# A change to a kernel

A Trainium2 kernel in raw Bass. Each change is traced through the code before it is run; then its result is given, and at the end why.

## The inputs

The reference program's inputs, by name, type and shape:

~~~text
x: float32 [128, 128, 64]
adj: float32 [128, 128, 128]
nodemask: float32 [128, 128]
L0_gnn_W1: float32 [128, 192]
L0_gnn_b1: float32 [192]
L0_gnn_W2: float32 [192, 64]
L0_gnn_b2: float32 [64]
L1_gnn_W0: float32 [64, 128]
L1_gnn_b0: float32 [128]
L1_gnn_W1: float32 [128, 128]
L1_gnn_b1: float32 [128]
L1_gnn_W2: float32 [128, 128]
L1_gnn_b2: float32 [128]
L1_gnn_Wout: float32 [128, 64]
L1_gnn_bout: float32 [64]
L2_gnn_weight: float32 [64, 64]
L2_gnn_bias: float32 [64]
L2_gnn_gamma: float32 [64]
L2_gnn_beta: float32 [64]
L3_gnn_t: float32 []
L3_gnn_W1: float32 [128, 64]
L3_gnn_b1: float32 [64]
L3_gnn_W2: float32 [64, 64]
L3_gnn_b2: float32 [64]
L3_gnn_E1: float32 [128, 64]
L3_gnn_be1: float32 [64]
L3_gnn_E2: float32 [64, 1]
L3_gnn_be2: float32 [1]
~~~

## The kernel

This version passes the check below. Parts that the changes do not touch are left out, as marked.

~~~python
import concourse.bass as bass
from concourse import mybir
from contextlib import ExitStack
F32 = mybir.dt.float32
F16 = mybir.dt.float16
I32 = mybir.dt.int32
ALU = mybir.AluOpType
ACT = mybir.ActivationFunctionType
AX = mybir.AxisListType
def gnn_stack_kernel(nc, a, out):
    B, N, F = a["x"].shape
    H = a["L0_gnn_W2"].shape[0]
    D1 = a["L1_gnn_W0"].shape[1]
    GS = 4
    NG = B // GS
    NI = NG // 2
    SU = 4
    SC = 2 * SU
    SS = 3
    SB = 2
    SW = 256
    MAXR = -(-N // SC)
    MINC = 2
    NC = MAXR - MINC
    MAXC = MAXR
    DIV, SH = 21846, 16
    EPS = 1e-5
    KEY = 257.0
    XC = 512
# ... lines 30 to 32 left out
    with ctx:
        def sb(name, shape, dt=F32):
            return ctx.enter_context(nc.sbuf_tensor(name, shape, dt))
        def sem(name):
            return ctx.enter_context(nc.semaphore(name))
        x = sb("x_all", [N, B * F])
        adjT = sb("adjT_all", [N, B * N])
        ident = sb("ident", [N, N])
        ident16 = sb("ident16", [N, N], F16)
        rankw = sb("rankw", [N, N], F16)
        ones16 = sb("ones16", [N, N], F16)
        ones = sb("ones", [N, N])
        key_i = sb("key_i", [N, MAXC + 1], I32)
        slot_key = sb("slot_key", [N, MAXC + 1])
        before16 = sb("before16", [N, N], F16)
        row_i = sb("row_i", [N, N], I32)
        row16 = sb("row16", [N, N], F16)
        row_slots = sb("row_slots", [N, N], F16)
        cand_i = sb("cand_i", [N, NC], I32)
        cand = sb("cand", [N, NC])
        eps_col = sb("eps_col", [N, 1])
        w1a = sb("w1a", [F, H])
        w1b = sb("w1b", [F, H])
        wac = sb("wac", [F + 1, 2 * H])
        wmax = sb("wmax", [N, 1])
        wmax_all = sb("wmax_all", [N, 1])
        wexp = sb("wexp", [N, 1])
        wscale = sb("wscale", [N, 1])
        unscale = sb("unscale", [N, 1])
# ... lines 62 to 70 left out
        l2w = sb("l2w", [2 * F, 2 * F])
# ... lines 72 to 74 left out
        l3wa = sb("l3wa", [2 * F, 2 * F])
        l3wb = sb("l3wb", [2 * F, 2 * F])
        l3wd = sb("l3wd", [F, F])
        l3b1 = sb("l3b1", [2 * F, 1])
        l3w2 = sb("l3w2", [2 * F, 2 * F])
        l3b2 = sb("l3b2", [N, F])
        nm_in = sb("nm_in", [B, N])
        nm = sb("nm", [N, B])
        rcnt = sb("rcnt", [N, 1])
        cnt_col = sb("cnt_col", [N, 1])
        bn6 = sb("bn6", [N, B, 6])
        var = sb("var", [N, B])
        dif = sb("dif", [N, B])
        msum = sb("msum", [N, B])
        std = sb("std", [N, B])
        rstd = sb("rstd", [N, B])
        nmr = sb("nmr", [N, B])
# ... lines 92 to 132 left out
        hT0 = sb("hT0", [F + 1, 2, GS * N])
# ... lines 134 to 137 left out
        hm2 = sb("hm2", [N, 2, 2 * N])
        hmTa = sb("hmTa", [N, 2, N])
        hmTb = sb("hmTb", [H - N + 1, 2, GS * N])
        SLOT = (1, 2, 4, 5)
# ... lines 142 to 147 left out
        slots = ctx.enter_context(nc.psum_tensor("slot_banks", [N, 4 * 512], F32))
        bank = [slots[:, n * 512:(n + 1) * 512] for n in range(4)]
        bank += [ctx.enter_context(nc.psum_tensor(f"bank{n}", [N, 512], F32)) for n in range(4, 8)]
        adj_v = a["adj"].rearrange("b i j -> i b j")
        x_v = a["x"].rearrange("b n f -> n b f")
        out_v = out.rearrange("b n f -> n b f")
        x3 = x[:, :].rearrange("p (b f) -> p b f", f=F)
        ds = bass.ds
        s_w0 = sem("layer0_weights_loaded")
        s_w = sem("later_weights_loaded")
        s_x = [sem(f"x_loaded{n}") for n in range(4)]
        s_adj = [sem(f"adj_loaded{p}") for p in range(2)]
        s_const = sem("constants_made")
        s_pstep = sem("pool_setup_step")
        s_vstep = sem("vector_setup_step")
        s_wmax = sem("weight_max_ready")
        s_wall = sem("weight_max_spread")
        s_nmT = sem("nodemask_transposed")
        s_nm = sem("nodemask_copied")
        s_cnt = sem("nodemask_counted")
        s_bn = sem("layernorm_stats_made")
        s_lnstep = sem("layernorm_step")
        s_var64 = sem("variances_ready")
        s_std = sem("std_ready")
        s_rstd = sem("rstd_ready")
        s_ln = sem("layernorm_scales_ready")
# ... lines 174 to 177 left out
        loads0 = [
# ... lines 179 to 184 left out
        loads = [
# ... lines 186 to 197 left out
            (l3w2[0:F, 0:F], a["L3_gnn_W2"]), (l3w2[F:2 * F, F:2 * F], a["L3_gnn_W2"]),
            (l3b2[:, :], spread(a["L3_gnn_b2"], F)),
        ]
        ALL_W0 = 16 * len(loads0)
        ALL_W = 16 * len(loads)
# ... lines 203 to 334 stand in the diff
        s_rank = sem("ranks_made")
        s_rs = sem("ranks_copied")
# ... lines 337 to 348 left out
        s_hostT = sem("host_ranks_copied")
        s_rs2 = sem("host_slot_ranks_made")
        s_h = sem("h_normalised")
        s_hTp = sem("h_transposed")
        s_hT = sem("h_transpose_copied")
# ... lines 354 to 376 left out
        def known(v):
            return isinstance(v, int)
        def pe_adj(pe, g, p, use):
            pe.wait_ge(s_adj[p], use * 16 + 16)
            pe.wait_ge(s_hostT, g)
            for q in range(GS):
                last = nc.tensor.transpose(pA3[:, q * N:(q + 1) * N], adj_in[:, p, q * N:(q + 1) * N], ident[:, :])
            last.then_inc(s_adjTp, 1)
        def pe_h(pe, g):
            for q in range(GS):
                last = nc.tensor.transpose(pH[0:F, q * N:(q + 1) * N], h0[:, q * F:(q + 1) * F], ident[:, :])
# ... lines 388 to 395 stand in the diff
            pe.wait_ge(s_mask, g + 1)
            pe.wait_ge(s_host, g)
            for q in range(GS):
                last = nc.tensor.matmul(pSmall[:, q:q + 1], mask[:, p, q * N:(q + 1) * N], ones16[:, 0:1],
                                        start=True, stop=True)
            last.then_inc(s_dc, 1)
# ... lines 402 to 405 left out
        def pe_first_rows(pe, g):
            pe.wait_ge(s_n, g + 1)
            nc.tensor.matmul(pSmall[:, 0:GS], before16[:, :], pieces[:, :], start=True, stop=True).then_inc(s_st, 1)
# ... lines 409 to 414 left out
        def pe_host_ranks(pe, g, p):
# ... lines 416 to 420 left out
            for q in range(GS):
                cols = slice(q * N, (q + 1) * N)
                nc.tensor.matmul(pA3[:, cols], rankT[:, cols], host[:, p, cols], start=False, stop=(q == GS - 1))
            for q in range(GS):
                cols = slice(q * N, (q + 1) * N)
                last = nc.tensor.matmul(pH[:, cols], host[:, p, cols], ident16[:, :], start=True, stop=True)
            last.then_inc(s_hr, 1)
        def pe_ac(pe, b, g, p, q):
            pe.wait_ge(s_hT, g + 1)
            pe.wait_ge(s_hi, b)
            if not (known(b) and b < 4):
                pe.wait_ge(s_hmT, b - 3)
            nc.tensor.matmul(pAC[:, 0:2 * H], hT0[:, p, q * N:(q + 1) * N], wac[:, :], start=True, stop=True)\
              .then_inc(s_AC, 1)
        def pe_transpose_sum(pe, b, g, p, q):
            pe.wait_ge(s_hm, b + 1)
            pe.wait_ge(s_hostT, g + 1)
# ... lines 438 to 449 left out
            nc.tensor.matmul(pT[:, N:2 * N], hm2[:, q % 2, N:2 * N], part, start=False, stop=True).then_inc(s_T, 1)
# ... lines 451 to 532 left out
        def act_adj(act, g, p):
            act.wait_ge(s_adjTp, g + 1)
            nc.scalar.activation(adjT[:, ds(g * (GS * N), GS * N)], pA3[:, :], ACT.Copy)
            nc.scalar.activation(sgn[:, :], pA3[:, :], ACT.Sign).then_inc(s_sg, 1)
            act.wait_ge(s_sg, g + 1)
            nc.scalar.activation(mask[:, p, :], sgn[:, :], ACT.Relu).then_inc(s_mask, 1)
# ... lines 539 to 541 left out
        def act_h(act, g):
            act.wait_ge(s_hTp, g)
            for q in range(GS):
                last = nc.scalar.activation(h0[:, q * F:(q + 1) * F], x[:, ds((g * GS + q) * F, F)], ACT.Relu,
                                            bias=nmr[:, ds(g * GS + q, 1)], scale=rstd[:, ds(g * GS + q, 1)])
            last.then_inc(s_h, 1)
        def act_rank(act, g, p, first, count):
            act.wait_ge(s_rank, g + 1)
            for t in range(first, first + count):
                last = nc.scalar.activation(rs[:, p, :, t, :], pA3[:, :].rearrange("p (q j) -> p q j", q=GS),
                                            ACT.Copy, bias=-float(t))
            if first + count == SC:
                last.then_inc(s_rs, 1)
        def act_rank_nodes(act, g):
            act.wait_ge(s_rkT, g + 1)
            act.wait_ge(s_first, g + 1)
            for q in range(GS):
                cols = slice(q * N, (q + 1) * N)
                last = nc.scalar.activation(rankT[:, cols], pA3[:, cols], ACT.Identity, bias=shift[:, q:q + 1])
            last.then_inc(s_rankT, 1)
        def act_host_ranks(act, g, p):
            act.wait_ge(s_hr, g + 1)
            nc.scalar.activation(ranks2, pA3[:, :], ACT.Copy)
            nc.scalar.activation(hostT[:, p, :], pH[:, :], ACT.Copy, scale=-1.0).then_inc(s_hostT, 1)
        def act_host_slots(act, g, p):
            act.wait_ge(s_hostT, g + 1)
            for t in range(SS):
                last = nc.scalar.activation(rs2[:, p, :, t, :], ranks2.rearrange("p (q j) -> p q j", q=GS),
                                            ACT.Copy, bias=-float(t))
            last.then_inc(s_rs2, 1)
        def act_degrees(act, g, p, updates):
            act.wait_ge(s_rank, g + 1)
            if updates is not None:
                act.wait_ge(s_W2, updates)
            nc.scalar.activation(hmTb[F:F + 1, p, :], pDeg[F:F + 1, :], ACT.Copy).then_inc(s_deg, 1)
# ... lines 577 to 603 left out
        def act_sum(act, b, p, q):
            act.wait_ge(s_T, b + 1)
            nc.scalar.activation(hmTa[:, q % 2, :], pT[:, 0:N], ACT.Copy, scale=unscale[:, 0:1])
            nc.scalar.activation(hmTb[0:H - N, p, q * N:(q + 1) * N], pT[0:H - N, N:2 * N], ACT.Copy,
                                 scale=unscale[0:H - N, 0:1]).then_inc(s_hmT, 1)
# ... lines 609 to 679 left out
        def dve_difference(dve, pos, old):
            at, at_old = (dve.snap(r, min_val=0, max_val=CH) for r in (pos, old))
            nc.vector.tensor_tensor(onediff[:, ds(at, CH)], onehot[:, ds(at, CH)], onehot[:, ds(at_old, CH)],
                                    ALU.subtract).then_inc(s_D, 1)
        def dve_half(k, q):
            sums = acc[:, q, :].rearrange("p (t h) -> p t h", t=SU)
            nc.vector.scalar_tensor_tensor(out=sums, in0=unit((q + k) % 2, 0, SU), scalar=0.0, in1=sums,
                                           op0=ALU.min, op1=ALU.add).then_inc(s_free[k], 1)
        def dve_slots(dve, b, g, u, q, regs, halfway, middle, beside, summed, late):
# ... lines 689 to 705 left out
            if not (known(b) and b == B - 1):
                g1, p1, q1 = group_of(b, g, u, q, -1)
# ... lines 708 to 724 left out
        def dve_update(dve, b):
# ... lines 726 to 728 left out
            nc.vector.tensor_tensor(xb, pU, xb, ALU.add).then_inc(s_x0, 1)
# ... lines 730 to 736 left out
        def pool_sum(pool, b, g, q, total, first):
# ... lines 738 to 747 left out
            nc.gpsimd.tensor_tensor(acc[:, q, 0:2 * H], acc[:, q, 0:2 * H], acc[:, q, 2 * H:4 * H], ALU.add)
            shared = acc2[:, q % 2, :]
            nc.gpsimd.tensor_tensor(shared[:, 0:H], shared[:, 0:H], shared[:, H:2 * H], ALU.add).then_inc(s_half, 1)
            pool.wait_ge(s_half, b + 1)
            nc.gpsimd.tensor_tensor(hm2[:, q % 2, 0:H], shared[:, 0:H], shared[:, 2 * H:3 * H], ALU.add).then_inc(s_hm, 1)
# ... lines 753 to 758 stand in the diff
                        load_adj(sp, 2 * i + p, p)
            @block.tensor
            def _(pe):
                regs = [pe.alloc_register(f"pe_{r}")
                        for r in ("own_chunk", "own_chunk_before", "onehot_place", "difference")]
# ... lines 764 to 780 stand in the diff
                            pe_ac(pe, b + 2, *group_of(b, g, u, q, -2))
                    def halfway():
                        if nxt is not None:
                            if q == 0:
                                pe_adj(pe, nxt, p, use)
                            if q == 1:
                                pe.wait_ge(s_h, nxt + 1)
# ... lines 788 to 796 left out
                    def between():
                        if not (known(b) and b < 1):
                            pe_transpose_sum(pe, b - 1, *group_of(b, g, u, q, 1))
                        if nxt is not None:
                            if q == 0:
                                if not (known(b) and b < 2):
                                    pe.wait_ge(s_x0, b - 1)
                                pe_degrees(pe, nxt, p)
# ... lines 805 to 809 left out
                pe_transpose_sum(pe, B - 1, NG - 1, 1, 3)
                pe_update(pe, B - 2, NG - 1, 1, 2)
# ... lines 812 to 829 stand in the diff
                        act_seed(act, b, q)
                    if q == 0 and not (known(g) and g == 0):
                        act_host_slots(act, g, u)
                    if not (known(b) and b + 2 >= B):
                        act_ac(act, b + 2, (q + 2) % GS)
                    if nxt is not None and q == 0:
                        act_adj(act, nxt, p)
                    if not (known(b) and b + 1 >= B):
                        act_pads(act, b + 1, *group_of(b, g, u, q, -1))
                    if nxt is not None:
                        if q == 1:
                            act_hT(act, nxt, p)
                            act_rank(act, nxt, p, 0, SC // 2)
                        if q == 2:
                            act_rank(act, nxt, p, SC // 2, SC // 2)
# ... lines 845 to 850 stand in the diff
                        act_sum(act, b - 1, *group_of(b, g, u, q, 1)[1:])
                    if nxt is not None and q == 3:
                        act_host_ranks(act, nxt, p)
                all_iterations(act, step)
                act_shared(act, B - 1, 3)
# ... lines 856 to 877 stand in the diff
                    def halfway():
                        if not (known(b) and b < 2):
# ... lines 880 to 899 left out
                    def late():
                        if nxt is not None:
                            if q == 0:
                                dve_rows(dve, nxt)
                            if q == 1:
# ... lines 905 to 910 stand in the diff
                    dve_update(dve, b)
                    dve_updated_stats(dve, b)
                dve.wait_ge(s_x0, B)
# ... lines 914 to 919 stand in the diff
                pool_low(pool, 0, 0)
                pool_low(pool, 1, 1)
                def step(b, g, u, q, nxt, p, use):
                    if not (known(b) and b + 2 >= B):
                        pool_low(pool, b + 2, (q + 2) % GS)
                    pool_sum(pool, b, g, q, total, first)
                all_iterations(pool, step)
# ... lines 927 to 936 left out
        def norm_h1(u, b, q):
            ins = nc.scalar.activation(h1[:, u, q, 0:F], x[:, ds((b + q) * F, F)], ACT.Relu,
                                       bias=nmr[:, ds(b + q, 1)], scale=rstd[:, ds(b + q, 1)])
            if q == GS - 1:
                ins.then_inc(s_hn1[u], 1)
        def l1_bank(u, st):
            return bank[4 * u + (2 if st == ST - 1 else st % 2)]
        def norm_graph(s_done, u, b, q, last):
            ins = nc.scalar.activation(hn[:, u, SLOT[q] * F:(SLOT[q] + 1) * F], x[:, ds((b + q) * F, F)], ACT.Relu,
                                       bias=nmr[:, ds(b + q, 1)], scale=rstd[:, ds(b + q, 1)])
            if last:
                ins.then_inc(s_done, 1)
        def grp(u, i):
            return 2 * i + u
        with nc.Block() as block:
            @block.tensor
            def _(pe):
# ... lines 954 to 956 left out
                pe.wait_ge(s_w, ALL_W)
                pe.wait_ge(s_one, 1)
                with pe.Fori(0, NI) as i:
                    for st in range(ST):
                        for u in range(2):
# ... lines 962 to 969 left out
                            for q in range(GS if st != 1 else 0):
                                cols = slice(q * N, (q + 1) * N)
# ... lines 972 to 977 left out
                                elif st in (2, 4):
                                    w = l1w1 if st == 2 else l1w2
                                    last = nc.tensor.matmul(ps[:, cols], hid[:, u, cols], w[:, :], start=True, stop=True)
                                else:
                                    last = nc.tensor.matmul(ps[:, q * F:(q + 1) * F], hid[:, u, cols], l1wo[:, :],
                                                            start=True, stop=True)
# ... lines 984 to 991 stand in the diff
                def group_pair(i, more):
                    for st in range(ST):
                        for u in range(2):
                            ps = l1_bank(u, st)
                            if st in (0, 1, 3, 5):
                                act.wait_ge(s_p1[u], ST * i + st + 1)
                            if st == 0:
                                nc.scalar.activation(aggT[:, u, :], ps[0:F + 1, :], ACT.Copy).then_inc(s_c1[u], 1)
                            elif st in (1, 3, 5):
                                nc.scalar.activation(hid[:, u, :], ps[:, :], ACT.Relu).then_inc(s_c1[u], 1)
                            elif more:
                                for q in {2: (0,), 4: (1,), 6: (2, 3)}[st]:
                                    norm_h1(u, GS * grp(u, i + 1), q)
                with act.Fori(0, NI - 1) as i:
                    group_pair(i, True)
                group_pair(NI - 1, False)
            @block.gpsimd
            def _(pool):
                g = nc.gpsimd
                g.memset(h1[:, :, :, F:F + 1], 1.0).then_inc(s_one, 1)
                g.memset(hn[:, :, :], 0.0)
                with pool.Fori(0, NI) as i:
                    for u in range(2):
                        pool.wait_ge(s_p1[u], ST * i + ST - 1)
                        adj_g = adjT[:, ds(grp(u, i) * GS * N, GS * N)].rearrange("p (q j) -> p q j", q=GS)
                        g.tensor_tensor(adj_g, adj_g, ident[:, :].unsqueeze(1).broadcast_to([N, GS, N]), ALU.add)
# ... lines 1018 to 1024 stand in the diff
                def pair_stats(i, first, count):
                    for e in range(first, first + count):
                        last = stats(2 * GS * i + e)
                    return last
                def group_pair(i, before):
                    for st in (2, 4):
                        for u in range(2):
                            dve.wait_ge(s_p1[u], ST * i + st + 1)
                            bias = l1b1 if st == 2 else l1b2
                            nc.vector.tensor_tensor(
                                msg[:, u, :].rearrange("p (q d) -> p q d", q=GS),
                                l1_bank(u, st)[:, :].rearrange("p (q d) -> p q d", q=GS),
                                bias[:, :].unsqueeze(1).broadcast_to([N, GS, D1]), ALU.add).then_inc(s_c1[u], 1)
# ... lines 1038 to 1050 left out
                    for u in range(2):
                        dve.wait_ge(s_c1[u], ST * i + ST)
                        nc.vector.tensor_tensor(up3[u], up3[u],
                                                nm[:, ds(GS * grp(u, i), GS)].unsqueeze(2).broadcast_to([N, GS, F]),
                                                ALU.mult).then_inc(s_t1[u], 1)
                    for u in range(2):
                        xg = x[:, ds(GS * grp(u, i) * F, GS * F)]
                        dve.wait_ge(s_t1[u], 2 * i + 1)
                        nc.vector.tensor_tensor(xg, xg, upd[:, u, :], ALU.add).then_inc(s_t1[u], 1)
# ... lines 1060 to 1084 left out
        with nc.Block() as block:
            @block.tensor
            def _(pe):
# ... lines 1088 to 1109 left out
                            neighbours(*ahead)
                        product(i, u)
                neighbours(0, 0)
# ... lines 1113 to 1120 stand in the diff
                with act.Fori(0, NI - 1) as i:
                    for u in range(2):
                        act.wait_ge(s_agg2[u], i + 1)
                        for q in range(GS):
                            norm_graph(s_hn2[u], u, GS * grp(u, i + 1), q, q == GS - 1)
            @block.vector
# ... lines 1127 to 1133 stand in the diff
                def write_y(i, u):
                    b0 = GS * grp(u, i)
                    dve.wait_ge(s_lin2[u], i + 1)
                    v.tensor_tensor(y[:, ds(b0 * F, GS * F)].rearrange("p (q f) -> p q f", q=GS),
                                    bank[4 * u + 1][:, 0:GS * F].rearrange("p (q f) -> p q f", q=GS),
                                    l2b[:, :].unsqueeze(1).broadcast_to([N, GS, F]), ALU.add).then_inc(s_y2[u], 1)
# ... lines 1140 to 1158 left out
                m0, q0, m1, q1 = (bn6[:, :, k] for k in (1, 2, 4, 5))
# ... lines 1160 to 1162 left out
                v.tensor_tensor(var[:, :], q0, q1, ALU.add).then_inc(s_sq, 1)
                dve.wait_ge(s_sq, 2)
                v.tensor_tensor(dif[:, :], dif[:, :], msum[:, :], ALU.add).then_inc(s_sq, 1)
                dve.wait_ge(s_sq, 3)
                v.scalar_tensor_tensor(out=ss[:, :], in0=dif[:, :], scalar=F / 2.0, in1=var[:, :],
                                       op0=ALU.mult, op1=ALU.add).then_inc(s_sq, 1)
# ... lines 1169 to 1197 left out
        def normalise(eng, ops, k):
            with eng.Fori(0, NXC // 2) as n:
                c = 2 * n + k
                ops.tensor_tensor(g3(yc(c)), g3(yc(c)), per_graph(ss, c), ALU.mult).then_inc(s_y[k], 1)
        def centre(eng, ops, k):
            with eng.Fori(0, NXC // 2) as n:
                c = 2 * n + k
                ops.tensor_tensor(g3(yc(c)), g3(yc(c)), per_feature(stat[:, 1, :]), ALU.subtract).then_inc(s_d[k], 1)
        with nc.Block() as block:
            @block.tensor
            def _(pe):
                for c in range(NXC):
                    pe.wait_ge(s_y[c % 2], c // 2 + 1)
                    last = nc.tensor.matmul(bank[0][0:GX, :], nm[:, c * GX:(c + 1) * GX], y[:, c * XC:(c + 1) * XC],
                                            start=(c == 0), stop=(c == NXC - 1))
                last.then_inc(s_ms, 1)
                pe.wait_ge(s_blk, 1)
                nc.tensor.matmul(bank[1][:, :], ones[0:GX, :], blk, start=True, stop=True).then_inc(s_tot, 1)
                for c in range(NXC):
                    pe.wait_ge(s_dq, c + 1)
                    nc.tensor.matmul(bank[2][0:GX, :], nm[:, c * GX:(c + 1) * GX], tmp[:, 2 + c % 2, :],
                                     start=(c == 0), stop=(c == NXC - 1)).then_inc(s_dms, 1)
                pe.wait_ge(s_blk, 2)
                nc.tensor.matmul(bank[3][:, :], ones[0:GX, :], blk, start=True, stop=True).then_inc(s_tot, 1)
            @block.vector
            def _(dve):
                v = nc.vector
                steps = [0]
                def settled(ins):
                    steps[0] += 1
                    ins.then_inc(s_vb, 1)
                    dve.wait_ge(s_vb, steps[0])
# ... lines 1230 to 1235 left out
                v.tensor_tensor(blk, bank[0][0:GX, :], block_mask, ALU.mult).then_inc(s_blk, 1)
                dve.wait_ge(s_tot, 1)
                settled(v.tensor_reduce(stat[:, 0, :], bank[1][:, :].rearrange("p (g f) -> p f g", f=F), AX.X, ALU.add))
                v.tensor_scalar(stat[:, 1, :], stat[:, 0, :], rcnt[:, :], None, ALU.mult).then_inc(s_mean, 1)
# ... lines 1240 to 1242 left out
                v.tensor_tensor(blk, bank[2][0:GX, :], block_mask, ALU.mult).then_inc(s_blk, 1)
# ... lines 1244 to 1249 left out
                def scale(c):
                    v.tensor_tensor(g3(yc(c)), g3(yc(c)), per_feature(stat[:, 5, :]), ALU.mult).then_inc(s_ya, 1)
# ... lines 1252 to 1258 left out
                for c in range(NXC):
                    if c + AHEAD < NXC:
                        scale(c + AHEAD)
                    if c % 2 == 0:
                        dve.wait_ge(s_yc, c + 1)
                        v.tensor_tensor(xc(c), xc(c), yc(c), ALU.add).then_inc(s_xn[0], 1)
                    if c >= 1:
# ... lines 1266 to 1272 stand in the diff
                for c in range(NXC):
                    act.wait_ge(s_d[c % 2], c // 2 + 1)
                    if c >= 2:
                        act.wait_ge(s_dms, c - 1)
                    act.activation(tmp[:, 2 + c % 2, :], yc(c), ACT.Square).then_inc(s_dq, 1)
                act.wait_ge(s_vb, 5)
                act.activation(stat[:, 4, :], stat[:, 3, :], ACT.Sqrt, bias=eps_col[:, 0:1]).then_inc(s_var, 1)
                for c in range(NXC):
                    act.wait_ge(s_yb, c + 1)
                    for b in range(c * GX, (c + 1) * GX):
# ... lines 1283 to 1289 stand in the diff
                g.memset(block_mask, 1.0).then_inc(s_cutmask, 1)
                pool.wait_ge(s_cutmask, 1)
                g.affine_select(out=block_mask, in_=block_mask, compare_op=ALU.is_ge, fill=0.0,
                                base=0, pattern=[[1, XC]], channel_multiplier=-F).then_inc(s_cutmask, 1)
                pool.wait_ge(s_cutmask, 2)
                g.affine_select(out=block_mask, in_=block_mask, compare_op=ALU.is_ge, fill=0.0,
                                base=F - 1, pattern=[[-1, XC]], channel_multiplier=F).then_inc(s_cutmask, 1)
# ... lines 1297 to 1300 left out
                def shift_chunk(c):
                    pool.wait_ge(s_ya, c + 1)
                    g.tensor_tensor(g3(yc(c)), g3(yc(c)), per_feature(beta[:, :]), ALU.add).then_inc(s_yb, 1)
                for c in range(AHEAD):
                    shift_chunk(c)
                for c in range(NXC):
                    if c + AHEAD < NXC:
                        shift_chunk(c + AHEAD)
                    if c % 2 == 1:
                        pool.wait_ge(s_yc, c + 1)
                        g.tensor_tensor(xc(c), xc(c), yc(c), ALU.add).then_inc(s_xn[1], 1)
# ... lines 1312 to 1320 left out
        with nc.Block() as block:
            @block.tensor
            def _(pe):
# ... lines 1324 to 1358 left out
                pairs(pe, pair)
                product(NI - 1, 1)
# ... lines 1361 to 1367 stand in the diff
                def pair(i, more):
                    for u in range(2):
                        if more:
                            act.wait_ge(s_agg3[u], i + 1)
                            for q in range(GS):
                                norm_graph(s_hn3[u], u, GS * grp(u, i + 1), q, q == GS - 1)
                        act.wait_ge(s_lin3[u], i + 1)
                        nc.scalar.activation(hid[:, u, 0:2 * N], bank[4 * u + 1][:, 0:2 * N], ACT.Tanh,
                                             bias=l3b1[:, 0:1]).then_inc(s_tanh[u], 1)
                with act.Fori(0, NI - 1) as i:
                    pair(i, True)
                pair(NI - 1, False)
            @block.vector
            def _(dve):
                v = nc.vector
                def copy_sums(i, u):
                    dve.wait_ge(s_agg3[u], i + 1)
                    v.tensor_copy(msg[:, u, :], bank[4 * u][:, :]).then_inc(s_aggs3[u], 1)
                def update(i, u):
                    if not (known(i) and i == 0):
                        dve.wait_ge(s_out[u], 16 * i)
                    v.tensor_tensor(upd[:, u, :].rearrange("p (q f) -> p q f", q=GS),
                                    x[:, ds(GS * grp(u, i) * F, GS * F)].rearrange("p (q f) -> p q f", q=GS),
                                    l3b2[:, :].unsqueeze(1).broadcast_to([N, GS, F]), ALU.add).then_inc(s_xb[u], 1)
# ... lines 1392 to 1406 left out
            def _(sp):
                with sp.Fori(0, NI) as i:
                    for u in range(2):
                        sp.wait_ge(s_new[u], i + 1)
                        sp.dma_start(out_v[:, ds(GS * grp(u, i), GS), :],
                                     upd[:, u, :].rearrange("p (q f) -> p q f", q=GS)).then_inc(s_out[u], 16)
                for u in range(2):
                    sp.wait_ge(s_out[u], 16 * NI)
# ... lines 1415 to 1435 left out
~~~

## The check

Each version is built for the chip and then run in the instruction-level simulator with its race detector on. The run must end, and the outputs must be finite and agree with the reference within bounds. A version can fail by a data race, a semaphore race, a deadlock, NaN or inf, wrong values, a read of memory that it has not written, or a refusal by the build. The simulator fills memory that was never written with NaN and refuses most reads of bytes that still belong to an earlier tile.

## Change 1, to the kernel above

~~~diff
--- before.py
+++ after.py
@@ -203,132 +203,35 @@
         def load_adj(eng, g, p):
             eng.dma_start(adj_in[:, p, :].rearrange("i (b j) -> i b j", j=N), adj_v[:, ds(GS * g, GS), :])\
                .then_inc(s_adj[p], 16)
-        def layernorm_std(act, n):
+        every = slice(0, B)
+        halves = (slice(0, B // 2), slice(B // 2, B))
+        def layernorm_std(act, n, cols=every):
             act.wait_ge(s_var64, n)
-            nc.scalar.activation(std[:, :], var[:, :], ACT.Sqrt, bias=eps_col[:, 0:1], scale=1.0 / F)\
+            nc.scalar.activation(std[:, cols], var[:, cols], ACT.Sqrt, bias=eps_col[:, 0:1], scale=1.0 / F)\
               .then_inc(s_std, 1)
-        def layernorm_scales(dve, n):
+        def layernorm_var(dve, n, cols=every):
             v = nc.vector
-            m0, q0, m1, q1 = (bn6[:, :, k] for k in (1, 2, 4, 5))
-            v.tensor_tensor(msum[:, :], m0, m1, ALU.add)
-            v.tensor_tensor(dif[:, :], m0, m1, ALU.subtract)
-            v.tensor_tensor(var[:, :], q0, q1, ALU.add).then_inc(s_lnstep, 1)
+            m0, q0, m1, q1 = (bn6[:, cols, k] for k in (1, 2, 4, 5))
+            v.tensor_tensor(msum[:, cols], m0, m1, ALU.add)
+            v.tensor_tensor(dif[:, cols], m0, m1, ALU.subtract)
+            v.tensor_tensor(var[:, cols], q0, q1, ALU.add).then_inc(s_lnstep, 1)
             dve.wait_ge(s_lnstep, 2 * n - 1)
-            v.scalar_tensor_tensor(out=dif[:, :], in0=dif[:, :], scalar=F / 4.0, in1=dif[:, :],
+            v.scalar_tensor_tensor(out=dif[:, cols], in0=dif[:, cols], scalar=F / 4.0, in1=dif[:, cols],
                                    op0=ALU.mult, op1=ALU.mult).then_inc(s_lnstep, 1)
             dve.wait_ge(s_lnstep, 2 * n)
-            v.tensor_tensor(var[:, :], var[:, :], dif[:, :], ALU.add).then_inc(s_var64, 1)
+            v.tensor_tensor(var[:, cols], var[:, cols], dif[:, cols], ALU.add).then_inc(s_var64, 1)
+        def layernorm_rstd(dve, n, cols=every):
+            v = nc.vector
             dve.wait_ge(s_std, n)
-            v.reciprocal(rstd[:, :], std[:, :]).then_inc(s_rstd, 1)
+            v.reciprocal(rstd[:, cols], std[:, cols]).then_inc(s_rstd, 1)
             dve.wait_ge(s_rstd, n)
-            v.scalar_tensor_tensor(out=nmr[:, :], in0=msum[:, :], scalar=-0.5, in1=rstd[:, :],
+            v.scalar_tensor_tensor(out=nmr[:, cols], in0=msum[:, cols], scalar=-0.5, in1=rstd[:, cols],
                                    op0=ALU.mult, op1=ALU.mult).then_inc(s_ln, 1)
+        def layernorm_scales(dve, n):
+            layernorm_var(dve, n)
+            layernorm_rstd(dve, n)
         def stats(b):
             return nc.vector.bn_stats(bn6[:, ds(b, 1), :].rearrange("p a t -> p (a t)"), x[:, ds(b * F, F)])
-        with nc.Block() as block:
-            @block.sync
-            def _(sp):
-                load_adj(sp, 0, 0)
-                for n in range(4):
-                    sp.dma_start(x3[:, 32 * n:32 * n + 32, :], x_v[:, 32 * n:32 * n + 32, :]).then_inc(s_x[n], 16)
-                load_adj(sp, 1, 1)
-                for dst, src in loads:
-                    sp.dma_start(dst, src).then_inc(s_w, 16)
-            @block.gpsimd
-            def _(pool):
-                g = nc.gpsimd
-                g.memset(ident[:, :], 0.0)
-                g.memset(ident16[:, :], 0.0)
-                g.memset(before16[:, :], 1.0)
-                g.memset(rankw[:, :], 1.0).then_inc(s_pstep, 1)
-                pool.wait_ge(s_pstep, 1)
-                for m in (ident, ident16):
-                    g.affine_select(out=m[:, :], in_=m[:, :], compare_op=ALU.not_equal, fill=1.0,
-                                    base=0, pattern=[[-1, N]], channel_multiplier=1)
-                g.affine_select(out=before16[:, :], in_=before16[:, :], compare_op=ALU.is_gt, fill=0.0,
-                                base=0, pattern=[[1, N]], channel_multiplier=-1)
-                g.affine_select(out=rankw[:, :], in_=rankw[:, :], compare_op=ALU.is_ge, fill=0.0,
-                                base=0, pattern=[[1, N]], channel_multiplier=-1).then_inc(s_pstep, 1)
-                pool.wait_ge(s_pstep, 2)
-                g.affine_select(out=rankw[:, :], in_=rankw[:, :], compare_op=ALU.not_equal, fill=KEY,
-                                base=0, pattern=[[-1, N]], channel_multiplier=1)
-                g.memset(ones16[:, :], 1.0)
-                g.memset(hm2[:, :, H:2 * N], 0.0)
-                g.memset(ones[:, :], 1.0)
-                g.memset(eps_col[:, :], EPS)
-                g.iota(row_i[:, :], pattern=[[1, N]], base=0, channel_multiplier=0)
-                g.iota(cand_i[:, :], pattern=[[1, NC]], base=MINC, channel_multiplier=0)
-                g.iota(key_i[:, :], pattern=[[SC, MAXC + 1]], base=int(KEY), channel_multiplier=0)\
-                 .then_inc(s_const, 1)
-                pool.wait_ge(s_wmax, 1)
-                g.partition_all_reduce(wmax_all[:, :], wmax[:, :], N, bass.bass_isa.ReduceOp.max)\
-                 .then_inc(s_wall, 1)
-            @block.scalar
-            def _(act):
-                for dst, src in loads0:
-                    act.dma_start(dst, src).then_inc(s_w0, 16)
-                act.wait_ge(s_const, 1)
-                layernorm_std(act, 1)
-            @block.tensor
-            def _(pe):
-                pe.wait_ge(s_const, 1)
-                pe.wait_ge(s_w0, ALL_W0)
-                nc.tensor.transpose(bank[0][:, 0:N], nm_in[:, :], ident[:, :]).then_inc(s_nmT, 1)
-                pe.wait_ge(s_nm, 1)
-                nc.tensor.matmul(bank[1][:, 0:B], ones[:, :], nm[:, :], start=True, stop=True).then_inc(s_cnt, 1)
-            @block.vector
-            def _(dve):
-                v = nc.vector
-                steps = [0]
-                def settled(ins):
-                    steps[0] += 1
-                    ins.then_inc(s_vstep, 1)
-                    dve.wait_ge(s_vstep, steps[0])
-                v.memset(wmax[:, :], 0.0)
-                v.memset(row_slots[:, :], 0.0)
-                v.memset(hT0[F:F + 1, :, :], 1.0)
-                for m in (l3wa, l3w2):
-                    v.memset(m[0:F, F:2 * F], 0.0)
-                    v.memset(m[F:2 * F, 0:F], 0.0)
-                for m in (l2w, l3wb):
-                    v.memset(m[0:F, 0:F], 0.0)
-                    v.memset(m[F:2 * F, F:2 * F], 0.0)
-                v.memset(wac[F:F + 1, H:2 * H], 0.0)
-                def x_stats(n):
-                    dve.wait_ge(s_x[n], 16)
-                    for b in range(n * B // 4, (n + 1) * B // 4):
-                        last = stats(b)
-                    last.then_inc(s_bn, 1)
-                x_stats(0)
-                x_stats(1)
-                dve.wait_ge(s_w0, ALL_W0)
-                settled(v.tensor_tensor(wac[0:F, 0:H], w1a[:, :], w1b[:, :], ALU.add))
-                v.tensor_copy(wac[0:F, H:2 * H], w1b[:, :])
-                settled(v.tensor_scalar(wac[:, 0:H], wac[:, 0:H], -1.0, None, ALU.mult))
-                v.tensor_reduce(wmax[0:F + 1, :], wac[:, :], AX.X, ALU.max, apply_absolute_value=True)\
-                 .then_inc(s_wmax, 1)
-                x_stats(2)
-                dve.wait_ge(s_nmT, 1)
-                v.tensor_copy(nm[:, :], bank[0][:, 0:B]).then_inc(s_nm, 1)
-                dve.wait_ge(s_cnt, 1)
-                settled(v.tensor_reduce(cnt_col[:, :], bank[1][:, 0:B], AX.X, ALU.add))
-                v.reciprocal(rcnt[:, :], cnt_col[:, :])
-                dve.wait_ge(s_wall, 1)
-                settled(v.tensor_scalar(wmax_all[:, :], wmax_all[:, :], 2.0 ** -60, None, ALU.max))
-                settled(v.tensor_scalar(wexp[:, :].bitcast(I32), wmax_all[:, :].bitcast(I32), 0x7F800000, None,
-                                        ALU.bitwise_and))
-                v.tensor_scalar(unscale[:, :], wexp[:, :], -(2.0 ** -8), None, ALU.mult)
-                settled(v.reciprocal(wscale[:, :], wexp[:, :]))
-                settled(v.tensor_scalar(wscale[:, :], wscale[:, :], 2.0 ** 8, None, ALU.mult))
-                settled(v.tensor_scalar(wac[:, :], wac[:, :], wscale[0:F + 1, :], None, ALU.mult))
-                dve.wait_ge(s_const, 1)
-                v.tensor_copy(slot_key[:, :], key_i[:, :])
-                v.tensor_copy(row16[:, :], row_i[:, :])
-                v.tensor_scalar(row_slots[0:1, :], row_i[0:1, :], -float(SS), None, ALU.mult)
-                v.tensor_scalar(cand[:, :], cand_i[:, :], float(SC), None, ALU.mult)
-                x_stats(3)
-                dve.wait_ge(s_bn, 4)
-                layernorm_scales(dve, 1)
         s_adjTp = sem("adj_transposed")
         s_sg = sem("sign_made")
         s_mask = sem("mask_made")
@@ -388,8 +291,6 @@
             last.then_inc(s_hTp, 1)
         def pe_rank(pe, g, p):
             pe.wait_ge(s_mask, g + 1)
-            if known(g) and g == 0:
-                pe.wait_ge(s_hT, 1)
             nc.tensor.matmul(pA3[:, :], rankw[:, :], mask[:, p, :], start=True, stop=True)
             nc.tensor.matmul(pDeg[:, :], ones16[:, :], mask[:, p, :], start=True, stop=True).then_inc(s_rank, 1)
         def pe_degrees(pe, g, p):
@@ -753,6 +654,12 @@
         with nc.Block() as block:
             @block.sync
             def _(sp):
+                load_adj(sp, 0, 0)
+                for n in range(4):
+                    sp.dma_start(x3[:, 32 * n:32 * n + 32, :], x_v[:, 32 * n:32 * n + 32, :]).then_inc(s_x[n], 16)
+                load_adj(sp, 1, 1)
+                for dst, src in loads:
+                    sp.dma_start(dst, src).then_inc(s_w, 16)
                 with sp.Fori(1, NI) as i:
                     for p in range(2):
                         sp.wait_ge(s_adjTp, 2 * i + p - 1)
@@ -764,17 +671,23 @@
                 pe.reg_mov(regs[0], 0)
                 pe.reg_mov(regs[2], 0)
                 pe.reg_mov(regs[3], 0)
-                pe.wait_ge(s_h, 1)
+                pe.wait_ge(s_const, 1)
                 pe_adj(pe, 0, 0, 0)
-                pe_h(pe, 0)
+                pe_degrees(pe, 0, 0)
                 pe_rank(pe, 0, 0)
-                pe_degrees(pe, 0, 0)
-                pe_ac(pe, 0, 0, 0, 0)
                 pe_sum_rows(pe, 0)
-                pe_ac(pe, 1, 0, 0, 1)
+                pe.wait_ge(s_w0, ALL_W0)
+                nc.tensor.transpose(bank[0][:, 0:N], nm_in[:, :], ident[:, :]).then_inc(s_nmT, 1)
                 pe_first_rows(pe, 0)
                 pe_rank_nodes(pe, 0, 0)
+                pe.wait_ge(s_nm, 1)
+                nc.tensor.matmul(bank[1][:, 0:B], ones[:, :], nm[:, :], start=True, stop=True).then_inc(s_cnt, 1)
                 pe_host_ranks(pe, 0, 0)
+                pe.wait_ge(s_h, 1)
+                pe.wait_ge(s_hostT, 1)
+                pe_h(pe, 0)
+                pe_ac(pe, 0, 0, 0, 0)
+                pe_ac(pe, 1, 0, 0, 1)
                 def step(b, g, u, q, nxt, p, use):
                     def first_done():
                         if not (known(b) and b + 2 >= B):
@@ -812,18 +725,24 @@
                 pe_update(pe, B - 1, NG - 1, 1, 3)
             @block.scalar
             def _(act):
+                for dst, src in loads0:
+                    act.dma_start(dst, src).then_inc(s_w0, 16)
+                act.wait_ge(s_const, 1)
+                nc.scalar.activation(std[:, 0:1], eps_col[:, 0:1], ACT.Sqrt)
+                act_adj(act, 0, 0)
+                act_rank(act, 0, 0, 0, SC)
+                act_degrees(act, 0, 0, None)
+                act_rank_nodes(act, 0)
+                act_host_ranks(act, 0, 0)
+                act_host_slots(act, 0, 0)
+                layernorm_std(act, 1, halves[0])
+                act.wait_ge(s_ln, 1)
                 act_h(act, 0)
-                act_adj(act, 0, 0)
                 act_hT(act, 0, 0)
                 act_h(act, 1)
-                act_rank(act, 0, 0, 0, SC)
-                act_degrees(act, 0, 0, None)
                 act_ac(act, 0, 0)
                 act_ac(act, 1, 1)
                 act_pads(act, 0, 0, 0, 0)
-                act_rank_nodes(act, 0)
-                act_host_ranks(act, 0, 0)
-                act_host_slots(act, 0, 0)
                 def step(b, g, u, q, nxt, p, use):
                     if not (known(b) and b == 0):
                         act_shared(act, b - 1, (q + 3) % GS)
@@ -845,6 +764,10 @@
                             act_degrees(act, nxt, p, None if known(nxt) and nxt < 2 else GS * nxt - GS)
                         if q == 3:
                             act_rank_nodes(act, nxt)
+                    if known(b) and b == 0:
+                        layernorm_std(act, 2, halves[1])
+                    if known(b) and b == GS - 1:
+                        act.wait_ge(s_ln, 2)
                     if q == 3 and not (known(g) and g + 2 >= NG):
                         act_h(act, g + 2)
                     if not (known(b) and b < 1):
@@ -856,22 +779,76 @@
                 act_sum(act, B - 1, 1, 3)
             @block.vector
             def _(dve):
+                v = nc.vector
+                steps = [0]
+                def settled(ins):
+                    steps[0] += 1
+                    ins.then_inc(s_vstep, 1)
+                    dve.wait_ge(s_vstep, steps[0])
+                v.memset(wmax[:, :], 0.0)
+                v.memset(row_slots[:, :], 0.0)
+                v.memset(hT0[F:F + 1, :, :], 1.0)
+                for m in (l3wa, l3w2):
+                    v.memset(m[0:F, F:2 * F], 0.0)
+                    v.memset(m[F:2 * F, 0:F], 0.0)
+                for m in (l2w, l3wb):
+                    v.memset(m[0:F, 0:F], 0.0)
+                    v.memset(m[F:2 * F, F:2 * F], 0.0)
+                v.memset(wac[F:F + 1, H:2 * H], 0.0)
+                def x_stats(n):
+                    dve.wait_ge(s_x[n], 16)
+                    for b in range(n * B // 4, (n + 1) * B // 4):
+                        last = stats(b)
+                    last.then_inc(s_bn, 1)
                 regs = [dve.alloc_register(f"dve_{r}")
                         for r in ("own_chunk", "own_chunk_before", "onehot_place", "onehot_place_before", "later_chunks")]
                 dve.reg_mov(regs[0], 0)
                 dve.reg_mov(regs[2], 0)
+                dve.wait_ge(s_const, 1)
+                v.tensor_copy(slot_key[:, :], key_i[:, :])
+                v.tensor_copy(row16[:, :], row_i[:, :])
+                v.tensor_scalar(row_slots[0:1, :], row_i[0:1, :], -float(SS), None, ALU.mult)
+                v.tensor_scalar(cand[:, :], cand_i[:, :], float(SC), None, ALU.mult)
                 dve_rows(dve, 0)
                 dve_full(dve, 0)
                 dve_count_full(dve, 0)
                 dve_own(dve, 0)
                 dve_left(dve, 0)
                 dve_pieces(dve, 0, 0)
+                x_stats(0)
+                dve.wait_ge(s_w0, ALL_W0)
+                settled(v.tensor_tensor(wac[0:F, 0:H], w1a[:, :], w1b[:, :], ALU.add))
+                v.tensor_copy(wac[0:F, H:2 * H], w1b[:, :])
+                settled(v.tensor_scalar(wac[:, 0:H], wac[:, 0:H], -1.0, None, ALU.mult))
+                v.tensor_reduce(wmax[0:F + 1, :], wac[:, :], AX.X, ALU.max, apply_absolute_value=True)\
+                 .then_inc(s_wmax, 1)
+                dve.wait_ge(s_nmT, 1)
+                v.tensor_copy(nm[:, :], bank[0][:, 0:B]).then_inc(s_nm, 1)
                 dve_first_rows(dve, 0, 0)
                 dve_from_first(dve, 0, 0)
                 dve_past_last(dve, 0)
                 dve_host_rows(dve, 0, 0)
+                x_stats(1)
+                dve.wait_ge(s_cnt, 1)
+                settled(v.tensor_reduce(cnt_col[:, :], bank[1][:, 0:B], AX.X, ALU.add))
+                v.reciprocal(rcnt[:, :], cnt_col[:, :])
+                dve.wait_ge(s_wall, 1)
+                settled(v.tensor_scalar(wmax_all[:, :], wmax_all[:, :], 2.0 ** -60, None, ALU.max))
+                settled(v.tensor_scalar(wexp[:, :].bitcast(I32), wmax_all[:, :].bitcast(I32), 0x7F800000, None,
+                                        ALU.bitwise_and))
+                v.tensor_scalar(unscale[:, :], wexp[:, :], -(2.0 ** -8), None, ALU.mult)
+                settled(v.reciprocal(wscale[:, :], wexp[:, :]))
+                settled(v.tensor_scalar(wscale[:, :], wscale[:, :], 2.0 ** 8, None, ALU.mult))
+                settled(v.tensor_scalar(wac[:, :], wac[:, :], wscale[0:F + 1, :], None, ALU.mult))
+                dve.wait_ge(s_bn, 2)
+                layernorm_var(dve, 1, halves[0])
+                layernorm_rstd(dve, 1, halves[0])
                 dve.wait_ge(s_rs, 1)
                 dve_onehot(dve, rs[:, 0, 0, :, :], 0, regs[2])
+                x_stats(2)
+                x_stats(3)
+                dve.wait_ge(s_bn, 4)
+                layernorm_var(dve, 2, halves[1])
                 dve.wait_ge(s_n, 1)
                 dve.reg_load(regs[4], chunks[0:1, 0:1])
                 def step(b, g, u, q, nxt, p, use):
@@ -905,6 +882,8 @@
                                 dve_pieces(dve, nxt, p)
                             if q == 2:
                                 dve_from_first(dve, nxt, p)
+                        if known(b) and b == 0:
+                            layernorm_rstd(dve, 2, halves[1])
                     dve_slots(dve, b, g, u, q, regs, halfway, middle, beside, summed, late)
                 all_iterations(dve, step, prefetch_back_edge=True)
                 for b in range(B - 2, B):
@@ -914,6 +893,33 @@
                 stats(B - 1).then_inc(s_bn0, 1)
             @block.gpsimd
             def _(pool):
+                g = nc.gpsimd
+                g.memset(ident[:, :], 0.0)
+                g.memset(ident16[:, :], 0.0)
+                g.memset(before16[:, :], 1.0)
+                g.memset(rankw[:, :], 1.0).then_inc(s_pstep, 1)
+                pool.wait_ge(s_pstep, 1)
+                for m in (ident, ident16):
+                    g.affine_select(out=m[:, :], in_=m[:, :], compare_op=ALU.not_equal, fill=1.0,
+                                    base=0, pattern=[[-1, N]], channel_multiplier=1)
+                g.affine_select(out=before16[:, :], in_=before16[:, :], compare_op=ALU.is_gt, fill=0.0,
+                                base=0, pattern=[[1, N]], channel_multiplier=-1)
+                g.affine_select(out=rankw[:, :], in_=rankw[:, :], compare_op=ALU.is_ge, fill=0.0,
+                                base=0, pattern=[[1, N]], channel_multiplier=-1).then_inc(s_pstep, 1)
+                pool.wait_ge(s_pstep, 2)
+                g.affine_select(out=rankw[:, :], in_=rankw[:, :], compare_op=ALU.not_equal, fill=KEY,
+                                base=0, pattern=[[-1, N]], channel_multiplier=1)
+                g.memset(ones16[:, :], 1.0)
+                g.memset(hm2[:, :, H:2 * N], 0.0)
+                g.memset(ones[:, :], 1.0)
+                g.memset(eps_col[:, :], EPS)
+                g.iota(row_i[:, :], pattern=[[1, N]], base=0, channel_multiplier=0)
+                g.iota(cand_i[:, :], pattern=[[1, NC]], base=MINC, channel_multiplier=0)
+                g.iota(key_i[:, :], pattern=[[SC, MAXC + 1]], base=int(KEY), channel_multiplier=0)\
+                 .then_inc(s_const, 1)
+                pool.wait_ge(s_wmax, 1)
+                g.partition_all_reduce(wmax_all[:, :], wmax[:, :], N, bass.bass_isa.ReduceOp.max)\
+                 .then_inc(s_wall, 1)
                 total = pool.alloc_register("pool_differences")
                 first = pool.alloc_register("pool_next_difference")
                 pool.reg_mov(total, 0)
@@ -984,8 +990,8 @@
                             last.then_inc(s_p1[u], 1)
             @block.scalar
             def _(act):
-                layernorm_std(act, 2)
-                act.wait_ge(s_ln, 2)
+                layernorm_std(act, 3)
+                act.wait_ge(s_ln, 3)
                 for u in range(2):
                     for q in range(GS):
                         norm_h1(u, GS * u, q)
@@ -1018,7 +1024,7 @@
             @block.vector
             def _(dve):
                 dve.wait_ge(s_bn0, 1)
-                layernorm_scales(dve, 2)
+                layernorm_scales(dve, 3)
                 dve.wait_ge(s_w, ALL_W)
                 nc.vector.tensor_tensor(l3wa[0:F, 0:F], l3wa[0:F, 0:F], l3wd[:, :], ALU.subtract)
                 nc.vector.tensor_tensor(l3wa[F:2 * F, F:2 * F], l3wa[F:2 * F, F:2 * F], l3wb[F:2 * F, 0:F], ALU.subtract)
@@ -1113,8 +1119,8 @@
                 pairs(pe, pair)
             @block.scalar
             def _(act):
-                layernorm_std(act, 3)
-                act.wait_ge(s_ln, 3)
+                layernorm_std(act, 4)
+                act.wait_ge(s_ln, 4)
                 for u in range(2):
                     for q in range(GS):
                         norm_graph(s_hn2[u], u, GS * u, q, q == GS - 1)
@@ -1127,7 +1133,7 @@
             def _(dve):
                 v = nc.vector
                 dve.wait_ge(s_bn1, NI)
-                layernorm_scales(dve, 3)
+                layernorm_scales(dve, 4)
                 def copy_sums(i, u):
                     dve.wait_ge(s_agg2[u], i + 1)
                     v.tensor_copy(msg[:, u, 0:2 * N], bank[4 * u][:, 0:2 * N]).then_inc(s_aggs2[u], 1)
@@ -1266,7 +1272,7 @@
                         chunk_stats(c - 1)
                 chunk_stats(NXC - 1)
                 dve.wait_ge(s_bn2, NXC)
-                layernorm_scales(dve, 4)
+                layernorm_scales(dve, 5)
             @block.scalar
             def _(act):
                 act.activation(ss[:, :], ss[:, :], ACT.Sqrt).then_inc(s_nrm, 1)
@@ -1283,7 +1289,7 @@
                         yb = y[:, b * F:(b + 1) * F]
                         last = act.activation(yb, yb, ACT.Relu, scale=nm[:, b:b + 1])
                     last.then_inc(s_yc, 1)
-                layernorm_std(act, 4)
+                layernorm_std(act, 5)
             @block.gpsimd
             def _(pool):
                 g = nc.gpsimd
@@ -1361,7 +1367,7 @@
             @block.scalar
             def _(act):
                 nc.scalar.activation(std[:, 0:1], eps_col[:, 0:1], ACT.Tanh)
-                act.wait_ge(s_ln, 4)
+                act.wait_ge(s_ln, 5)
                 for u in range(2):
                     for q in range(GS):
                         norm_graph(s_hn3[u], u, GS * u, q, q == GS - 1)
~~~

### Trace

1. Hunks in order.
- Layernorm helpers: `layernorm_var`, `layernorm_rstd` and `layernorm_std` take `cols`; `bn6`, `msum`, `dif`, `var`, `std`, `rstd`, `nmr`. The setup block is removed.
- `pe_rank`: the wait on `s_hT` for g = 0 goes; `pA3`, `pDeg`.
- Sync: the loads move into the main block; `adj_in`, `x`, later weights.
- Tensor prologue: reordered; bank[0], bank[1], `pH`, `pA3`, `pSmall`.
- Scalar prologue: `loads0`, a warm-up Sqrt on `std[:, 0:1]`, rank work first, layernorm 1, then h.
- Scalar step: std 2 at b = 0, `s_ln` 2 at b = 3.
- Vector prologue: memsets, constant copies, stats and weight work interleaved with rank work.
- Vector `late`: `layernorm_rstd(dve, 2, halves[1])` at b = 0.
- Pool: constants ahead of `pool_low`.
- Later blocks: layernorm numbers 2, 3, 4 become 3, 4, 5.

2. Layernorm counts. Call n increments `s_lnstep` twice and waits 2n-1 and 2n: 1,2 then 3,4, then 5,6; last call 9,10. `s_var64`, `s_std`, `s_rstd`, `s_ln` gain one per call. Every printed std call has the matching n: 1, 2, 3, 4, 5. The last block waits `s_ln` 5. The numbering agrees.

3. Halves. The loads cover 32 graphs each, four times, so B = 128 and the halves are 0:64 and 64:128. `x_stats(0)` and `x_stats(1)` cover graphs 0..63, followed by `dve.wait_ge(s_bn, 2)`; the second half follows `s_bn` 4. ACT prologue uses groups 0 and 1, graphs 0..7. At b = 3 `act.wait_ge(s_ln, 2)` precedes `act_h(g + 2)`, graphs 8..11, so even a reader of the second half (group 16 onward) comes after it. The guard needs b = 0 and b = 3 to be Python ints; printed guards such as `known(b) and b < 4` expect that, while `all_iterations` is left out. Could the second `nmr` write hit an ACT read? Columns 64:128 against 0:8: disjoint.

4. Block barrier removed: who writes constants before their readers? Pool increments `s_const` on its last iota. PE, ACT and DVE each wait `s_const` 1 before use. The increment belongs to completion by all eight cores, and each core takes its instructions in order, so `ident`, `rankw`, `ones16`, `eps_col` and the zero part of `hm2` have landed.

5. `wac`, `unscale` and the ones row of `hT0` are DVE writes read by `pe_ac` and `act_sum`. PE waits `s_h` 1, which needs ACT past `s_ln` 1, which DVE raises after all the `settled` steps. `unscale` precedes a settled reciprocal, so it is complete too. The new path replaces the barrier.

6. Banks 0 and 1. PE writes bank[0]; DVE copies after `s_nmT` 1 and raises `s_nm`. PE waits `s_nm`, writes bank[1]; DVE reduces after `s_cnt` 1, settled. Slot work in the steps reuses these banks. PE has by then waited `s_h` 1, and ACT `s_ln` 1, both later than the reduction. No reader is left in either bank. Only the `slots` tensor covers them.

7. `pH` and `pA3`. The removed `s_hT` wait suggests `pDeg` may share the bank of `pH`; its alias is in left-out lines. Printed order now: `pe_adj`, `pe_degrees`, then `pe_rank` after `s_mask` 1, which follows both ACT reads of `pA3`. `pe_rank` raises `s_rank`; ACT reads `pA3` and `pDeg`, then later runs `act_rank_nodes`. `pe_host_ranks` writes `pH`; ACT reads it and raises `s_hostT`. Only then, through `pe.wait_ge(s_hostT, 1)`, does `pe_h` write `pH`. No h transpose precedes `pe_rank(0)` any more, so the dropped wait guarded nothing that remains.

8. Deadlock in the prologue. PE needs `s_adj[0]`, then `s_mask` (ACT after `s_const`), then DVE pieces, which stand before DVE waits on weights. PE issues the mask transpose before `pe_first_rows`; DVE waits `s_nmT` before `dve_first_rows`. PE's `s_nm` wait comes before `pe_host_ranks`; DVE raises it before the host rows. ACT waits `s_var64` 1 after its host work, whose DVE inputs come before the stats. DVE waits `s_std` 1, which ACT then meets. Pool's `s_wall` needs only `s_wmax`. PE waits `s_h` 1, ACT waits `s_hTp` 1 through `act_hT`, PE raises it before `pe_ac`. `pe_ac(1)` waits `s_hi` 1, and ACT reaches `act_ac` after `act_h(1)`, which needs only `s_hTp` 1. No cycle in the printed lines.

9. Deadlock at b = 0. DVE raises `s_var64` 2 before the first step; ACT's std 2 stands in step 0, and DVE waits for it in `late` of step 0. ACT work ahead of it is the step-0 AC and adjacency work, which PE feeds from `first_done` and `halfway`, and the pads work. Nothing printed there needs DVE's step 1.

10. Same-engine ordering. Warm-up `std[:, 0:1]` and std 1 write the same bytes; `act_adj` waits `s_sg` 1, an own later increment, so the warm-up has completed. DVE: `slot_key`, `row16`, `row_slots`, `cand` are now written directly ahead of `dve_rows(dve, 0)`, where formerly several settled steps and a block end lay between. The Trainium skill says the DRAIN after every DVE op does not make a same-engine read-after-write safe. Would `dve_rows` read `cand` in its first instruction, after a wait that only PE meets? Its body is left out. A first instruction that touches only the degrees, with an own wait behind it, would order all four copies. This stays open.

11. Loads. Later weights were already in flight across the former block end, with `s_w` waited only later; DVE memsets cover other quadrants of `l2w`, `l3wa`, `l3wb`, `l3w2`. The only `adj_in` reload, from i = 1, waits `s_adjTp` as before.

12. Weighing. Counts, bank reuse, constants and the halves all close on named waits. The riskiest new access is DVE's read of `cand` or `slot_key` soon after their writes, whose deciding lines are absent; should it fail it would be a data race. For the riskiest printed access, `pe_h` into `pH`, `pe.wait_ge(s_hostT, 1)` closes it. The forecast is a pass, with a real reserve for that unordered read.

Verdict before the run: it passes the check (chance of passing: 62 in 100).

### Result

The version failed with a data race.

~~~text
RaceCondition: Single-core race (core 0)
WRITE(row_slots) without proper synchronization with prior op WRITE(row_slots) which is DVE instruction #2, but this WRITE is only synchronized with DVE instructions through #0.
Prior Instruction I-5947 : DVE Memset out=[dt.uint32@row_slots_set:[[64, 128], [1, 64]]] mode=Const constant=0 
Current Instruction I-5963 : DVE TensorScalarPtr out=[dt.float16@row_slots_set:[[128, 1], [1, 128]]] in=[dt.int32@row_i_set:[[128, 1], [1, 128]], -3] op0=AluOpType.mult reverse0=False op1=AluOpType.bypass reverse1=False apply_transpose=False is_tensor_scalar_addr=False is_scalar_tensor_tensor=False is_tensor_tensor_scan=False negate_second_output=False 
~~~

## Trying a fix

The message sets the current write I-5963, the `v.tensor_scalar` into `row_slots[0:1, :]`, against prior write I-5947, DVE instruction #2, the `v.memset(row_slots[:, :], 0.0)`. DVE is synchronized with itself only through #0. Both write partition 0. Formerly four `settled` steps ran between them on the weights; change 1 moved the constant copies ahead of all `settled` calls, leaving only `dve.wait_ge(s_const, 1)`, which Pool raises. Step 10 considered reads of the copies, not this earlier write. A repair can be an own DVE increment and wait, or an explicit drain, after the memset. Settling the last memset orders every memset once. The same slip likely awaits the copies: `dve_rows` now follows directly, and left-out bodies read `slot_key` or `cand`. Settling the `cand` write orders all four.

~~~diff
--- before.py
+++ after.py
@@ -795,5 +795,5 @@
                     v.memset(m[0:F, 0:F], 0.0)
                     v.memset(m[F:2 * F, F:2 * F], 0.0)
-                v.memset(wac[F:F + 1, H:2 * H], 0.0)
+                settled(v.memset(wac[F:F + 1, H:2 * H], 0.0))
                 def x_stats(n):
                     dve.wait_ge(s_x[n], 16)
@@ -809,5 +809,5 @@
                 v.tensor_copy(row16[:, :], row_i[:, :])
                 v.tensor_scalar(row_slots[0:1, :], row_i[0:1, :], -float(SS), None, ALU.mult)
-                v.tensor_scalar(cand[:, :], cand_i[:, :], float(SC), None, ALU.mult)
+                settled(v.tensor_scalar(cand[:, :], cand_i[:, :], float(SC), None, ALU.mult))
                 dve_rows(dve, 0)
                 dve_full(dve, 0)
~~~

The first wait completes all DVE memsets before the `row_slots` write; the second completes the four copies before `dve_rows`. `settled` counts its own calls, so the `s_vstep` targets shift by two together, and both waits depend only on DVE's own finished work, so no cycle arises. The remaining risk is a fault the early stop hid: a bank alias or an order in left-out bodies of the reordered prologue. A pass is more likely than not. Chance of passing: 73 in 100.

The patched version passed the check.

The pass confirms that own-completion waits cure the fault for the check (the patched version was not run on a chip). The `cand` hunk rests on a guess at left-out lines and was not tested alone; it may over-order. Only the first hunk can have removed the printed race, since the second stands after the reported `row_slots` write. Settling the `row_slots` memset itself would serve too. "Formerly four `settled` steps" is false: eight stood between the writes, seven on the weights and one on `cnt_col`.

## Why change 1 failed

The rule that decides the case comes from the message: the checker takes DVE program order as no ordering between two writes of the same bytes. Before the change, the `settled` waits between them, each on a later DVE completion, protected these lines.

On a chip no harm is expected. The Trainium skill's PSUM page calls the VectorE queue strict FIFO, and its Vector page reports that one intervening DVE op removed the measured stale read. Here 12 stand between (ten memsets, two copies). That measurement concerns a read after a write, so it supports this without proving it for two writes.

On a chip. Only the checker objects to this; by the code and the pages no harm to the result on a chip follows (not run).

The trace in hindsight. Step 10 went wrong. It said that `slot_key`, `row16`, `row_slots`, `cand` are "now written directly ahead of `dve_rows(dve, 0)`" and looked only downstream, at readers. It never looked upstream for an earlier write of the same bytes, although the same hunk prints `v.memset(row_slots[:, :], 0.0)` above. It was also wrong that "several settled steps" formerly lay between the copies and `dve_rows`: all eight `settled` calls stood before the copies, and the own waits after them were those on `s_bn`, `s_lnstep` and `s_rstd`. For DVE it treated the same-engine hazard as read-after-write only, although the same step had checked two ACT writes of `std[:, 0:1]` against each other.

Step 12 then claimed that "Counts, bank reuse, constants and the halves all close on named waits", which is false for the constant `row_slots`. Step 11 looked at the memsets only against the weight loads. Step 8 is inexact where it puts the DVE inputs of the ACT host work "before the stats": `x_stats(0)` stands ahead of `dve_host_rows(dve, 0, 0)`. It waits only on `s_x[0]`, so this adds no cycle.

The doubt step 10 did raise, a read of the copies in `dve_rows`, is not shown by the runs as a fault. The patched version has a `settled` wait after `cand`, which closes it either way.

To carry over. When compute instructions off TensorE are moved ahead of waits on their own engine, list for each moved write every earlier write of the same bytes on that engine, and find between them an explicit drain or a wait that counts the completion of the earlier write or of a later compute instruction on that engine. A wait on another engine's semaphore does not serve unless that engine had waited for the first write.
